# Moving the x2 scratch store from SP copies to GpSimd indirect scatters with row numbers

A Trainium2 kernel in raw Bass, reviewed for correctness before it was run.

## The reference

~~~python
import numpy as np
import jax
import jax.numpy as jnp
def _softmax(x, axis=-1):
    return jax.nn.softmax(x, axis=axis)
def _gelu(x):
    return jax.nn.gelu(x, approximate=True)
def _silu(x):
    return jax.nn.silu(x)
def _sigmoid(x):
    return jax.nn.sigmoid(x)
def _layernorm(x, axis=-1, eps=1e-05):
    m = jnp.mean(x, axis=axis, keepdims=True)
    v = jnp.var(x, axis=axis, keepdims=True)
    return (x - m) / jnp.sqrt(v + eps)
def _scatter_add(tgt, idx, src, axis=0):
    return tgt.at[idx].add(src)
def _segment_sum(src, seg, n):
    return jax.ops.segment_sum(src, seg, n)
kernel_name = 'mk_xattn_ffn_d1_seqx_r4_e16a37'
def setup_inputs(seed: int=0):
    np.random.seed(seed)
    _w = jnp.asarray
    def _rec_inputs():
        import jax
        import jax.numpy as jnp
        _rk = jax.random.key(seed)
        x = -0.0002928 + 1 * jax.random.normal(jax.random.fold_in(_rk, 1), (128, 128, 256), jnp.float32)
        _lenS = 128 - jax.random.randint(jax.random.fold_in(_rk, 7), (128,), 0, max(1, 128 // 4) + 1, jnp.int32)
        _lenS2 = 128 - jax.random.randint(jax.random.fold_in(_rk, 8), (128,), 0, max(1, 128 // 4) + 1, jnp.int32)
        _ctx_1024P = jax.random.normal(jax.random.fold_in(_rk, 11), (128, 16, 256), jnp.float32)
        _ctx_1024c = jax.random.dirichlet(jax.random.fold_in(_rk, 511), 0.3 * jnp.ones((16,), jnp.float32), (128, 128))
        _ctx_1024t = jnp.einsum('bsk,bkd->bsd', _ctx_1024c, _ctx_1024P)
        _ctx_1024t = _ctx_1024t * jax.lax.rsqrt(jnp.mean(jnp.square(_ctx_1024t)) + 1e-12) * 0.953939
        ctx_1024 = -1.39393e-06 + 0.999914 * (_ctx_1024t + 0.3 * jax.random.normal(jax.random.fold_in(_rk, 611), (128, 128, 256), jnp.float32))
        return (x, ctx_1024)
    x, ctx_1024 = _rec_inputs()
    def _L0_xattn_setup():
        import jax, jax.numpy as jnp
        import numpy as np
        B, T, D, H = (2, 512, 256, 16)
        DH = D // H
        key = jax.random.key(seed)
        ks = jax.random.split(key, 11)
        s = 1.0 / np.sqrt(D)
        return {'q': jax.random.normal(ks[0], (B, T, D), jnp.float32), 'k': jax.random.normal(ks[1], (B, T, D), jnp.float32), 'v': jax.random.normal(ks[2], (B, T, D), jnp.float32), 'wq_w': jax.random.normal(ks[3], (D, D), jnp.float32) * s, 'wq_b': jnp.zeros((D,), jnp.float32), 'wk_w': jax.random.normal(ks[4], (D, D), jnp.float32) * s, 'wk_b': jnp.zeros((D,), jnp.float32), 'wv_w': jax.random.normal(ks[5], (D, D), jnp.float32) * s, 'wv_b': jnp.zeros((D,), jnp.float32), 'wo_w': jax.random.normal(ks[6], (D, D), jnp.float32) * s, 'wo_b': jnp.zeros((D,), jnp.float32)}
    _L0_xattn_all = _L0_xattn_setup()
    _L0_xattn_in = {k: v for k, v in _L0_xattn_all.items() if k in ('wq_w', 'wq_b', 'wk_w', 'wk_b', 'wv_w', 'wv_b', 'wo_w', 'wo_b')}
    del _L0_xattn_all
    def _L0_ffn_setup():
        import jax, jax.numpy as jnp
        import numpy as np
        B, T, D, E, H = (8, 512, 256, 8, 64)
        LN_EPS = 1e-05
        key = jax.random.key(seed)
        ks = jax.random.split(key, 4)
        return {'x': jax.random.normal(ks[0], (B, T, D), dtype=jnp.float32), 'Wg': jax.random.normal(ks[1], (E, D), dtype=jnp.float32) * 0.02, 'ln_scale': jnp.ones((E, D), dtype=jnp.float32), 'ln_bias': jnp.zeros((E, D), dtype=jnp.float32), 'W1': jax.random.normal(ks[2], (E, D, H), dtype=jnp.float32) * 0.02, 'b1': jnp.zeros((E, H), dtype=jnp.float32), 'W2': jax.random.normal(ks[3], (E, H, D), dtype=jnp.float32) * 0.02, 'b2': jnp.zeros((E, D), dtype=jnp.float32)}
    _L0_ffn_all = _L0_ffn_setup()
    _L0_ffn_in = {k: v for k, v in _L0_ffn_all.items() if k in ('Wg', 'ln_scale', 'ln_bias', 'W1', 'b1', 'W2', 'b2')}
    del _L0_ffn_all
    return {'x': x, 'ctx_1024': ctx_1024, 'L0_xattn_wq_w': _L0_xattn_in['wq_w'], 'L0_xattn_wq_b': _L0_xattn_in['wq_b'], 'L0_xattn_wk_w': _L0_xattn_in['wk_w'], 'L0_xattn_wk_b': _L0_xattn_in['wk_b'], 'L0_xattn_wv_w': _L0_xattn_in['wv_w'], 'L0_xattn_wv_b': _L0_xattn_in['wv_b'], 'L0_xattn_wo_w': _L0_xattn_in['wo_w'], 'L0_xattn_wo_b': _L0_xattn_in['wo_b'], 'L0_ffn_Wg': _L0_ffn_in['Wg'], 'L0_ffn_ln_scale': _L0_ffn_in['ln_scale'], 'L0_ffn_ln_bias': _L0_ffn_in['ln_bias'], 'L0_ffn_W1': _L0_ffn_in['W1'], 'L0_ffn_b1': _L0_ffn_in['b1'], 'L0_ffn_W2': _L0_ffn_in['W2'], 'L0_ffn_b2': _L0_ffn_in['b2']}
def reference(x, ctx_1024, L0_xattn_wq_w, L0_xattn_wq_b, L0_xattn_wk_w, L0_xattn_wk_b, L0_xattn_wv_w, L0_xattn_wv_b, L0_xattn_wo_w, L0_xattn_wo_b, L0_ffn_Wg, L0_ffn_ln_scale, L0_ffn_ln_bias, L0_ffn_W1, L0_ffn_b1, L0_ffn_W2, L0_ffn_b2):
    import jax
    import jax.numpy as jnp
    def _L0_xattn_ref(q, k, v, wq_w, wq_b, wk_w, wk_b, wv_w, wv_b, wo_w, wo_b):
        import jax, jax.numpy as jnp
        import numpy as np
        B, T, D, H = (2, 512, 256, 16)
        DH = D // H
        b, t, d = q.shape
        wq = (q @ wq_w.T + wq_b).reshape(b, t, H, DH)
        wk = (k @ wk_w.T + wk_b).reshape(b, t, H, DH)
        wv = (v @ wv_w.T + wv_b).reshape(b, t, H, DH)
        scores = jnp.einsum('bthd,bshd->bhts', wq, wk) / jnp.sqrt(jnp.float32(DH))
        probs = jax.nn.softmax(scores, axis=-1)
        attn = jnp.einsum('bhts,bshd->bthd', probs, wv)
        attn = attn.reshape(b, t, d)
        return attn @ wo_w.T + wo_b
    def _L0_ffn_ref(x, Wg, ln_scale, ln_bias, W1, b1, W2, b2):
        import jax, jax.numpy as jnp
        import numpy as np
        B, T, D, E, H = (8, 512, 256, 8, 64)
        LN_EPS = 1e-05
        Bs, Ts, Ds = x.shape
        xt = x.reshape(Bs * Ts, Ds)
        logits = xt @ Wg.T
        top1 = jnp.argmax(logits, axis=-1)
        mu = jnp.mean(xt, axis=-1, keepdims=True)
        var = jnp.mean(jnp.square(xt - mu), axis=-1, keepdims=True)
        xhat = (xt - mu) * jax.lax.rsqrt(var + LN_EPS)
        n_experts = Wg.shape[0]
        def body(y, p):
            s_e, b_e, w1, bb1, w2, bb2, eid = p
            h = jax.nn.gelu((xhat * s_e + b_e) @ w1 + bb1, approximate=False)
            out = h @ w2 + bb2
            mask = (top1 == eid)[:, None].astype(out.dtype)
            return (y + mask * out, None)
        y0 = jnp.zeros_like(xt)
        y, _ = jax.lax.scan(body, y0, (ln_scale, ln_bias, W1, b1, W2, b2, jnp.arange(n_experts)))
        return y.reshape(Bs, Ts, Ds)
    x = x + _L0_xattn_ref(_layernorm(x, axis=-1), ctx_1024, ctx_1024, L0_xattn_wq_w, L0_xattn_wq_b, L0_xattn_wk_w, L0_xattn_wk_b, L0_xattn_wv_w, L0_xattn_wv_b, L0_xattn_wo_w, L0_xattn_wo_b)
    x = x + _L0_ffn_ref(_layernorm(x, axis=-1), L0_ffn_Wg, L0_ffn_ln_scale, L0_ffn_ln_bias, L0_ffn_W1, L0_ffn_b1, L0_ffn_W2, L0_ffn_b2)
    return x
_drawn_inputs = setup_inputs
def setup_inputs(seed=0):
    import zlib
    import numpy as np
    out = dict(_drawn_inputs(seed))
    spreads = {'L0_xattn_wq_b': (0.0, 0.327),
     'L0_xattn_wk_b': (0.0, 2.0),
     'L0_xattn_wv_b': (0.0, 0.1),
     'L0_xattn_wo_b': (0.0, 0.1),
     'L0_ffn_ln_scale': (1.0, 0.6),
     'L0_ffn_ln_bias': (0.0, 2.0),
     'L0_ffn_b1': (0.0, 0.8),
     'L0_ffn_b2': (0.0, 0.1)}
    factors = {}
    for name, (base, spread) in spreads.items():
        noise = np.random.default_rng([zlib.crc32(name.encode()), seed]).standard_normal(out[name].shape)
        drawn = base * np.exp(spread * noise) if base else spread * noise
        out[name] = jnp.asarray(drawn.astype(out[name].dtype))
    for name, factor in factors.items():
        out[name] = (out[name] * factor).astype(out[name].dtype)
    return out
~~~

## The kernel before

This version passed the check below.

Parts that the change does not touch are left out, as marked.

~~~python
from contextlib import ExitStack
import concourse.bass as bass
from concourse import mybir
F32 = mybir.dt.float32
F32R = mybir.dt.float32r
BF16 = mybir.dt.bfloat16
ALU = mybir.AluOpType
ACT = mybir.ActivationFunctionType
AX_X = mybir.AxisListType.X
P = 128
EPS = 1e-5
FAR = -float(2**30)
def at(per_group, group, k):
    return group * per_group + k
def wait(engine, semaphore, value):
    if value > 0:
        engine.wait_ge(semaphore, value)
def xattn_moe(nc, x, ctx_in, wq, bq, wk, bk, wv, bv, wo, bo, wg, ln_s, ln_b, w1, b1, w2, b2, out):
    BATCH, T, D = x.shape
    E, _, HID = w1.shape
    DH = 16
    H = D // DH
    C = D // P
    HC = H // C
    GB = 4
    GT = GB * T
    GROUPS = BATCH // GB
    UNITS = GB * C
    MC = E * HID // P
    LAST = GROUPS - 1
    EC = P // HID
    assert T == P and D == 256 and GROUPS % 2 == 0 and GROUPS > 4 and GROUPS * GB == BATCH
    Q_PARTS = (0, 0, 0, 1, 1, 2)
    K_PARTS = (0, 1, 2, 0, 1, 0)
    NPROD = len(Q_PARTS)
    KP = NPROD * DH
    PACK = 16 * NPROD
    EP = 32
    HP = 2 * DH
    ITEMS = 10
    x_v = x.rearrange("(g b) t d -> g t b d", b=GB)
    c_v = ctx_in.rearrange("(g b) t d -> g t b d", b=GB)
    out_v = out.rearrange("(g b) t d -> g t b d", b=GB)
    x2_dram = nc.dram_tensor("x2_scratch", [BATCH, T, D], F32, kind="Internal").ap()
    x2_v = x2_dram.rearrange("(g b) t d -> g t b d", b=GB)
    with ExitStack() as stack:
        def sb(name, shape, dt=F32):
            return stack.enter_context(nc.sbuf_tensor(name, shape, dt))
        def sem(name):
            return stack.enter_context(nc.semaphore(name))
        ident = sb("ident", [P, P])
        ident_bf = sb("ident_bf", [P, P], BF16)
        ones_row = sb("ones_row", [1, P])
        far_sel = sb("far_sel", [E, MC * EC, HID], BF16)
        wqT, wkT, wvT, woT = ([sb(n + part, [P, C, D]) for part in ("_hi", "_lo")] for n in ("wqT", "wkT", "wvT", "woT"))
        w1_hi, w1_lo = (sb(n, [P, C, E, HID]) for n in ("w1_hi", "w1_lo"))
        w2_hi, w2_lo = (sb(n, [P, MC, D]) for n in ("w2_hi", "w2_lo"))
        rows = sb("rows", [3 * C + MC, P])
        rows_h = sb("rows_h", [2 * C, P])
        cols = sb("cols", [P, 3 * C + MC])
        erows = sb("erows", [3 * E, D])
        ecols = sb("ecols", [P, C, 3 * E])
        wg_pad = sb("wg_pad", [P, C, EP])
        c1 = sb("c1", [P, MC])
        bo_row = sb("bo_row", [1, D])
        bo_all = sb("bo_all", [P, D])
        b2f = sb("b2f", [3 * EP, D])
        b2r = sb("b2r", [3 * EP, D])
        b2p = sb("b2p", [3 * EP, D], BF16)
        rank = sb("rank", [P, E])
        xin = [sb(f"xin{n}", [P, GB, D]) for n in range(2)]
        cin = sb("cin", [P, GB, D])
        stats = sb("stats", [P, GB, 6])
        mv = sb("mv", [P, GB, 2])
        ve = sb("ve", [P, GB])
        rstd = sb("rstd", [P, GB])
        rstd2 = sb("rstd2", [P, GB])
        neg_half = sb("neg_half", [P, GB])
        neg_one = sb("neg_one", [P, GB])
        neg_mean = sb("neg_mean", [P, GB])
        shift = sb("shift", [P, GB])
        eps = sb("eps", [P, GB])
        xn = sb("xn", [P, GB, D])
        xT = [sb("xT" + part, [P, C, GT]) for part in ("_hi", "_lo")]
        cT = [sb("cT" + part, [P, C, GT]) for part in ("_hi", "_lo")]
        z32 = [sb("q32", [P, C, GT]), sb("k32", [P, C, GT])]
        parts = [sb("q_parts", [P, 3, C, GT], BF16), sb("k_parts", [P, 3, C, GT], BF16)]
        packed = [[sb(f"{z}_packed{n}", [P, H, GT], BF16) for n in range(2)] for z in "qk"]
        v1 = [sb(f"v{n}", [P, GB, H, HP]) for n in range(2)]
        xb = [sb(f"xb{n}", [P, GB, D]) for n in range(2)]
        negmax = [sb(f"negmax{n}", [P, HC]) for n in range(2)]
        negmax_p = [sb(f"negmax_p{n}", [P, 2 * HC], BF16) for n in range(2)]
        negmaxT = [sb(f"negmaxT{n}", [2 * HC, P], BF16) for n in range(2)]
        pT = [sb(f"pT{n}", [P, HC * P]) for n in range(2)]
        w1s = pT[1][:].rearrange("p (c e h) -> p c e h", c=C, e=E)
        w2s = pT[0][:].rearrange("p (m d) -> p m d", m=MC)
        recip = sb("recip", [P, H])
        uvT = sb("uvT", [P, 512])
        attn = sb("attn", [P, H, DH])
        aT = [[sb(f"aT{n}{part}", [P, C, P]) for part in ("_hi", "_lo")] for n in range(2)]
        SPLIT = ((0, 0), (0, 1), (1, 0))
        def rows_of(packed_n):
            return packed_n[:, :, :].rearrange("p h t -> p (h t)").bitcast(F32).rearrange("p (m t) -> p m t", t=GT)
        hT_hi, hT_lo = ([rows_of(packed[0][n])[:, k * MC:(k + 1) * MC, :] for n in range(2)] for k in range(2))
        xhT_hi, xhT_lo = ([rows_of(packed[1][n])[:, k * C:(k + 1) * C, :] for n in range(2)] for k in range(2))
        xhT = z32
        hidden32 = [pT[m // 2][:, m % 2 * GT:(m % 2 + 1) * GT] for m in range(MC)]
        logitT = sb("logitT", [P, P])
        top = sb("top", [P, GB])
        hit = sb("hit", [P, GB, E])
        first = sb("first", [P, GB, E])
        onehot = sb("onehot", [P, GB, 3, EP], BF16)
        onehotT = [sb(f"onehotT{n}", [3 * EP, GT], BF16) for n in range(2)]
        offhotT = [sb(f"offhotT{n}", [3 * EP, GT], BF16) for n in range(2)]
        def psum(name, shape, dt=F32):
            return stack.enter_context(nc.psum_tensor(name, shape, dt))
        s_ps = psum("s_ps", [P, 2 * 512])
        st_ps = psum("st_ps", [P, 2 * 512])
        pv_ps = psum("pv_ps", [P, 512])
        t_ps = psum("t_ps", [P, 512])
        pp_ps = [psum(f"pp_ps{n}", [P, 512]) for n in range(2)]
        pv = pv_ps[:].rearrange("p (h d) -> p h d", h=H)
        attnT_ps = t_ps[:, 0:D]
        maxT_ps = t_ps[0:2 * HC, D:D + P // 2].bitcast(BF16)
        def slot(m, j):
            return j * C + m
        Y_BANK = (0, 1, 0, 0)
        def y_ps(b):
            return pp_ps[Y_BANK[b]][:, 0:D]
        def later(n, u, units):
            n, u = n + (u + units) // UNITS, (u + units) % UNITS
            return (n, u) if n <= LAST else None
        s_small, s_w, s_wf = sem("small_loaded"), sem("weights_loaded"), sem("ffn_weights_loaded")
        s_const, s_wt, s_wtc = sem("constants"), sem("weight_transposed"), sem("weight_kept")
        s_b2z, s_wl, s_pad, s_bo = (sem(n) for n in ("b2_cleared", "weight_lo_done", "pad_rows_cleared", "bo_kept"))
        s_set, s_pc = sem("dve_setup"), sem("pool_constant_step")
        s_rowh = sem("bias_rows_by_head")
        ld_x, ld_c = [sem(f"x_loaded{n}") for n in range(2)], sem("ctx_loaded")
        st_x2 = [sem(f"x2_stored{n}") for n in range(2)]
        pk = [[sem(f"{z}_packed_done{n}") for n in range(2)] for z in "qk"]
        s_bn, s_mv, s_ve, s_nm, s_rstd, s_shift, s_xn, s_xb = (sem(n) for n in (
            "bn_stats_done", "mean_var_done", "var_eps_done", "neg_mean_done", "rstd_done", "shift_done", "xn_done",
            "xb_done"))
        ld_mx = [sem(f"max_rows_loaded{n}") for n in range(2)]
        s_tl = sem("transposed_lo_done")
        s_pp, s_pe = sem("projection_in_psum"), sem("projection_kept")
        s_r, s_mid, s_lo = sem("remainder_done"), sem("mid_done"), sem("lo_done")
        s_s, s_red, s_hi, s_mp, s_mt, s_mte, s_st, s_exp, s_pv, s_rc, s_nrm = (sem(n) for n in (
            "scores_ready", "max_done", "max_hi_done", "max_parts_done", "max_transposed", "max_kept",
            "scoresT_ready", "exp_done", "pv_ready", "recip_done", "attn_normed"))
        s_uv, s_tpv = sem("pvT_kept"), sem("pv_transposed")
        s_at, s_ath, s_ate = sem("attn_transposed"), sem("attnT_hi_done"), sem("attnT_kept")
        s_y, s_x2 = sem("wo_ready"), sem("x2_done")
        CONSTS = 4 + E + 1 + 2 + 1 + 1
        SETUP_DVE = C + 7 + 4
        SLICES = [((1, 5),), ((1, 6),), ((1, 7),), ((1, 8),), ((1, 9),), ((2, 0), (2, 1)), ((2, 2), (2, 3)), ((2, 4),)]
        def turned_at(n, u):
            n, b = (n, u // 2 - 1 - (u + 1) % 2) if u > 2 else (n - 1, GB - 2 + (u + 1) // 2)
            return (n, b) if n >= 0 else None
        NR = 3 * C + MC
        def by_head(t):
            return t.rearrange("p c (m d h) -> p (c m) h d", m=C, h=HC)
        def in_bank(ps, by_heads):
            return ps[:].rearrange("p (k h d) -> p k h d", k=C * C, h=HC) if by_heads else ps[:]
        weight_banks = []
        for dst in (wqT, wkT):
            weight_banks.append((by_head(dst[0][:]).bitcast(F32R), C * D, True))
        for dst in (wvT, woT):
            weight_banks.append((dst[0][:].rearrange("p c d -> p (c d)").bitcast(F32R), C * D, False))
        BANKS = len(weight_banks) + 2
        f_ld = [sem(f"ffn_x2_loaded{n}") for n in range(2)]
        f_st = [sem(f"ffn_out_stored{n}") for n in range(2)]
        (f_bn, f_mv, f_v1, f_r1, f_v2, f_v3, f_v4, f_r2, f_r12, f_xn) = (sem("ffn_" + n) for n in (
            "bn_stats", "mean_var", "var_eps", "rstd1", "var2a", "var2", "var2_eps", "rstd2", "rstd12", "xhat"))
        (f_tr, f_tre, f_g, f_gk, f_oh, f_ot, f_ote, f_h, f_he, f_y, f_out) = (sem("ffn_" + n) for n in (
            "xhatT_in_psum", "xhatT_kept", "logits_ready", "routing_step", "onehot_done", "onehotT_in_psum",
            "onehotT_kept", "hidden_in_psum", "hidden_kept", "out_in_psum", "out_done"))
        f_hh, f_hl, f_xh, f_xl, f_cp = (sem("ffn_" + n) for n in (
            "hidden_hi_done", "hidden_lo_done", "xhatT_hi_done", "xhatT_lo_done", "x2_copied"))
        f_gl, f_gle = sem("ffn_logitsT_in_psum"), sem("ffn_logitsT_kept")
        GK = 5
        tr_ps = pp_ps
# ... lines 183 to 185 left out
        g_ps = t_ps[:, P:P + GB * EP].rearrange("p (b e) -> p b e", e=EP)[:, :, 0:E]
        onehotT_ps = pv_ps[0:3 * EP, 0:GT // 2].bitcast(BF16)
        def ffn_load(sp, n):
            src = x2_v[n]
            wait(sp, f_xn, at(GB, n - 2, GB))
            wait(sp, f_cp, at(1, n - 2, 1))
            sp.dma_start(xin[n % 2][:], src).then_inc(f_ld[n % 2], 16)
        def ffn_sync(sp):
            def store(n):
                dst = out_v[n]
                sp.wait_ge(f_out, at(GB, n, GB))
                sp.dma_start(dst, xb[n % 2][:]).then_inc(f_st[n % 2], 16)
            def group(n):
                if n + 2 <= LAST:
                    ffn_load(sp, n + 2)
                store(n)
            for n in range(GROUPS):
                group(n)
            for n in range(2):
                sp.wait_ge(f_st[n], 8 * GROUPS)
        def ffn_pool(pool):
            g = nc.gpsimd
            def norm(n):
                one = at(1, n, 1)
                pool.wait_ge(f_mv, at(GB, n, GB))
                g.tensor_tensor(ve[:], mv[:, :, 1], eps[:], ALU.add).then_inc(f_v1, 1)
                pool.wait_ge(f_v1, one)
                g.tensor_tensor(rstd[:], ve[:], neg_half[:], ALU.pow).then_inc(f_r1, 1)
                pool.wait_ge(f_r1, one)
                g.tensor_tensor(ve[:], mv[:, :, 1], rstd[:], ALU.mult).then_inc(f_v2, 1)
                pool.wait_ge(f_v2, one)
                g.tensor_tensor(rstd2[:], ve[:], rstd[:], ALU.mult).then_inc(f_v3, 1)
                pool.wait_ge(f_v3, one)
                g.tensor_tensor(ve[:], rstd2[:], eps[:], ALU.add).then_inc(f_v4, 1)
                pool.wait_ge(f_v4, one)
                g.tensor_tensor(rstd2[:], ve[:], neg_half[:], ALU.pow).then_inc(f_r2, 1)
                pool.wait_ge(f_r2, one)
                g.tensor_tensor(rstd[:], rstd[:], rstd2[:], ALU.mult).then_inc(f_r12, 1)
            def lo_of_xT(n):
                pool.wait_ge(f_xh, at(C, n, C))
                g.tensor_tensor(xhT_lo[n % 2][:, 1, :].bitcast(F32R), xhT[n % 2][:, 1, :], xhT_hi[n % 2][:, 1, :],
                                ALU.subtract).then_inc(f_xl, 1)
            norm(0)
            norm(1)
            lo_of_xT(0)
            def group(n):
                more = n < LAST
                if n + 2 <= LAST:
                    norm(n + 2)
                if more:
                    lo_of_xT(n + 1)
            for n in range(GROUPS):
                group(n)
        def ffn_act(act):
            a = nc.scalar
            def keep_xT(n, c):
                act.wait_ge(f_tr, at(C, n, c + 1))
                a.copy(xhT[n % 2][:, c, :], tr_ps[c][:]).then_inc(f_tre, 1)
            def keep_onehot(n):
                act.wait_ge(f_ot, at(1, n, 1))
                a.activation(offhotT[n % 2][:], onehotT_ps, ACT.Copy, bias=-1.0).then_inc(f_ote, 1)
            def gelu(n, m):
                act.wait_ge(f_h, at(MC, n, m + 1))
                wait(act, f_hl, at(MC, n - 1, m + 1))
                a.activation(hidden32[m], h_ps[m % 2], ACT.Gelu, bias=c1[:, m:m + 1]).then_inc(f_he, 1)
            def copy(n):
                act.wait_ge(f_ld[n % 2], (n // 2 + 1) * 16)
                wait(act, f_st[n % 2], (n // 2) * 16)
                a.copy(xb[n % 2][:], xin[n % 2][:]).then_inc(f_cp, 1)
            for c in range(C):
                keep_xT(0, c)
            act.wait_ge(st_x2[0], 8 * GROUPS)
            copy(0)
            def group(n):
                keep_onehot(n)
                for m in range(MC):
                    gelu(n, m)
                    if m == 1:
                        a.copy(onehotT[n % 2][:], onehotT_ps)
                    if m == 1 and n < LAST:
                        if n == 0:
                            act.wait_ge(st_x2[1], 8 * GROUPS)
                        copy(n + 1)
                if n < LAST:
                    for c in range(C):
                        keep_xT(n + 1, c)
            for n in range(GROUPS):
                group(n)
        def ffn_stats_of(dve, n):
            v = nc.vector
            dve.wait_ge(f_ld[n % 2], (n // 2 + 1) * 16)
            for b in range(GB):
                v.bn_stats(stats[:, b, :], xin[n % 2][:, b, :]).then_inc(f_bn, 1)
            for b in range(GB):
                count = at(GB, n, b + 1)
                dve.wait_ge(s_const, 1)
                dve.wait_ge(f_bn, count)
                v.bn_aggr(mv[:, b, :], stats[:, b, :]).then_inc(f_mv, 1)
        def ffn_normalise(dve, n):
            v = nc.vector
            dve.wait_ge(f_r12, at(1, n, 1))
            wait(dve, f_tr, at(C, n - 1, C))
            for b in range(GB):
                v.tensor_scalar(xn[:, b, :], xin[n % 2][:, b, :], mv[:, b, 0:1], rstd[:, b:b + 1],
                                ALU.subtract, ALU.mult).then_inc(f_xn, 1)
        def ffn_dve(dve):
            v = nc.vector
            def route(n):
                dve.wait_ge(f_g, at(1, n, 1))
                lg = g_ps
                topb = top[:].unsqueeze(2).broadcast_to([P, GB, E])
                v.tensor_reduce(top[:], lg, AX_X, ALU.max).then_inc(f_gk, 1)
                dve.wait_ge(f_gk, at(GK, n, 1))
                v.tensor_tensor(hit[:], lg, topb, ALU.is_equal).then_inc(f_gk, 1)
                dve.wait_ge(f_gk, at(GK, n, 2))
# ... lines 301 to 312 left out
            def add(n, b):
                dve.wait_ge(f_y, at(GB, n, b + 1))
                if b == 0:
                    dve.wait_ge(f_cp, at(1, n, 1))
                xr = xb[n % 2][:, b, :]
                v.tensor_tensor(xr, xr, o_ps[b % 2], ALU.add).then_inc(f_out, 1)
            def split_hidden(n, m):
# ... lines 320 to 334 left out
            def group(n):
# ... lines 336 to 351 left out
                add(n, 3)
            for n in range(GROUPS):
                group(n)
        def ffn_pe(pe):
# ... lines 356 to 396 left out
            def output(n, b):
# ... lines 398 to 406 left out
                t.matmul(o, onehotT[n % 2][:, tok], b2p[:], start=False, stop=True).then_inc(f_y, 1)
            pe.wait_ge(s_x2, GROUPS * GB)
            for c in range(C):
                turn(0, c)
            gate(0)
            turn_logits(0)
            def group(n):
                more = n < LAST
                hidden(n, 0)
                turn_onehot(n)
                hidden(n, 1)
                mask(n, 0)
                mask(n, 1)
                for m in range(2, MC):
                    hidden(n, m)
                    mask(n, m)
                if more:
                    for c in range(C):
                        turn(n + 1, c)
                for b in range(GB):
                    output(n, b)
                    if b == 1 and more:
                        gate(n + 1)
                    if b == 2 and more:
                        turn_logits(n + 1)
            for n in range(GROUPS):
                group(n)
        def set_one_rows(engine, n):
            engine.memset(packed[1][n][KP:KP + 2, :, :].rearrange("p h t -> p (h t)"), 1.0).then_inc(s_pad, 1)
        block = stack.enter_context(nc.Block())
        @block.sync
        def _(sp):
            def load_x(g):
                src = x_v[g]
                wait(sp, s_xb, at(1, g - 2, 1))
                sp.dma_start(xin[g % 2][:], src).then_inc(ld_x[g % 2], 16)
            def load_c(g):
                wait(sp, s_pp, at(ITEMS, g - 1, 4))
                sp.dma_start(cin[:], c_v[g]).then_inc(ld_c, 16)
            def store_x2(g):
                dst = x2_v[g]
                wait(sp, s_x2, at(GB, g, GB))
                sp.dma_start(dst, xb[g % 2][:]).then_inc(st_x2[g % 2], 16)
            def pack(g, z, part):
                if part == 0:
                    sp.wait_ge(s_pe, at(ITEMS, g, 6 + 2 * z))
                elif part == 1:
                    sp.wait_ge(s_mid, at(2, g, z + 1))
                else:
                    sp.wait_ge(s_lo, at(2, g, z + 1))
                for i, which in enumerate((Q_PARTS, K_PARTS)[z]):
                    if which == part:
                        sp.dma_start(packed[z][g % 2][i:KP:NPROD, :, :].rearrange("d (h c) t -> d h (c t)", c=C),
                                     parts[z][:, part, :, :].rearrange("p c t -> p (c t)")).then_inc(pk[z][g % 2], 16)
            def load_max(n, u):
                tok = slice(u // C * T, (u // C + 1) * T)
                sp.wait_ge(s_mte, at(UNITS, n, u + 1))
                sp.dma_start(packed[0][n % 2][KP:KP + 2, u % C:H:C, tok], negmaxT[u % 2][:]).then_inc(ld_mx[u % 2], 16)
            for v, t in ((wq, xn[:, 0:C, :]), (wk, xn[:, C:2 * C, :]),
                         (wv, z32[0][:, 0, :].rearrange("p (c d) -> p c d", c=C)),
                         (wo, z32[0][:, 1, :].rearrange("p (c d) -> p c d", c=C))):
                sp.dma_start(t, v.rearrange("(c p) d -> p c d", p=P)).then_inc(s_w, 16)
            load_x(0)
            load_c(0)
            for n, v in enumerate((bq, bk, bv)):
                sp.dma_start(rows[n * C:(n + 1) * C, :], v.rearrange("(c p) -> c p", p=P)).then_inc(s_small, 16)
            sp.dma_start(rows[3 * C:3 * C + MC, :], b1.rearrange("(m e) h -> m (e h)", e=EC)).then_inc(s_small, 16)
            for n, v in enumerate((wg, ln_s, ln_b)):
                sp.dma_start(erows[n * E:(n + 1) * E, :], v).then_inc(s_small, 16)
            sp.dma_start(bo_row[:], bo.rearrange("(a d) -> a d", a=1)).then_inc(s_small, 16)
            sp.wait_ge(s_b2z, 1)
            for k in range(3):
                sp.dma_start(b2f[k * EP:k * EP + E, :], b2).then_inc(s_small, 16)
            for c in range(C):
                sp.dma_start(w1s[:, c, :, :], w1[:, c * P:(c + 1) * P, :].rearrange("e p h -> p e h")).then_inc(s_wf, 16)
            sp.dma_start(w2s, w2.rearrange("e h d -> (e h) d").rearrange("(m p) d -> p m d", p=P)).then_inc(s_wf, 16)
            load_x(1)
            load_c(1)
            for part in range(3):
                for z in range(2):
                    pack(0, z, part)
            load_x(2)
            for u in range(2):
                load_max(0, u)
            def group(g):
                if g + 2 <= LAST:
                    load_c(g + 2)
                if later(g, 0, 2):
                    load_max(*later(g, 0, 2))
                if g < LAST:
                    pack(g + 1, 0, 0)
                if later(g, 1, 2):
                    load_max(*later(g, 1, 2))
                if g < LAST:
                    pack(g + 1, 0, 1)
                if later(g, 2, 2):
                    load_max(*later(g, 2, 2))
                if g < LAST:
                    pack(g + 1, 0, 2)
                    pack(g + 1, 1, 0)
                if g > 0:
                    store_x2(g - 1)
                if later(g, 3, 2):
                    load_max(*later(g, 3, 2))
                if g < LAST:
                    pack(g + 1, 1, 1)
                if later(g, 4, 2):
                    load_max(*later(g, 4, 2))
                if g < LAST:
                    pack(g + 1, 1, 2)
                if later(g, 5, 2):
                    load_max(*later(g, 5, 2))
                if g + 3 <= LAST:
                    load_x(g + 3)
                if later(g, 6, 2):
                    load_max(*later(g, 6, 2))
                if later(g, 7, 2):
                    load_max(*later(g, 7, 2))
            for n in range(GROUPS):
                group(n)
            for n in range(2):
                sp.wait_ge(s_xb, GROUPS - 1 + n)
                sp.wait_ge(st_x2[n], 16)
                ffn_load(sp, n)
            store_x2(LAST)
            for n in range(2):
                sp.wait_ge(st_x2[n], 8 * GROUPS)
            ffn_sync(sp)
        @block.gpsimd
        def _(pool):
            g = nc.gpsimd
            g.memset(ident[:], 0.0).then_inc(s_pc, 1)
            g.memset(far_sel[:], 0.0).then_inc(s_pc, 1)
            g.memset(neg_half[:], -0.5).then_inc(s_const, 1)
            g.memset(eps[:], EPS).then_inc(s_const, 1)
            g.memset(neg_one[:], -1.0).then_inc(s_const, 1)
            g.memset(ones_row[:], 1.0).then_inc(s_const, 1)
            for e in range(E):
                g.memset(rank[:, e:e + 1], float(E - e)).then_inc(s_const, 1)
            pool.wait_ge(s_pc, 2)
            g.affine_select(out=ident[:], in_=ident[:], compare_op=ALU.not_equal, fill=1.0, base=0,
                            pattern=[[-1, P]], channel_multiplier=1).then_inc(s_pc, 1)
            g.affine_select(out=far_sel[:], in_=far_sel[:], compare_op=ALU.not_equal, fill=-FAR, base=0,
                            pattern=[[-1, MC * EC], [0, HID]], channel_multiplier=1).then_inc(s_const, 1)
            for n in range(2):
                g.memset(v1[n][:], 1.0).then_inc(s_const, 1)
            pool.wait_ge(s_pc, 3)
            g.tensor_copy(ident_bf[:], ident[:]).then_inc(s_const, 1)
            def norm(n):
                pool.wait_ge(s_mv, at(GB, n, GB))
                g.tensor_tensor(ve[:], mv[:, :, 1], eps[:], ALU.add).then_inc(s_ve, 1)
                wait(pool, s_xn, at(GB, n - 1, GB))
                pool.wait_ge(s_ve, at(1, n, 1))
                g.tensor_tensor(rstd[:], ve[:], neg_half[:], ALU.pow).then_inc(s_rstd, 1)
                g.tensor_tensor(neg_mean[:], mv[:, :, 0], neg_one[:], ALU.mult).then_inc(s_nm, 1)
                pool.wait_ge(s_rstd, at(1, n, 1))
                pool.wait_ge(s_nm, at(1, n, 1))
                g.tensor_tensor(shift[:], neg_mean[:], rstd[:], ALU.mult).then_inc(s_shift, 1)
            def lo(n, z):
                pool.wait_ge(s_mid, at(2, n, z + 1))
                g.tensor_tensor(parts[z][:, 2, :, :], z32[z][:], parts[z][:, 1, :, :], ALU.subtract).then_inc(s_lo, 1)
            def residual(n):
                pool.wait_ge(s_xn, at(GB, n, GB))
                wait(pool, st_x2[n % 2], (n // 2) * 16)
                for b in range(GB):
                    last = g.tensor_tensor(xb[n % 2][:, b, :], xin[n % 2][:, b, :], bo_all[:], ALU.add)
                last.then_inc(s_xb, 1)
            norm(0)
            pool.wait_ge(s_bo, 1)
            residual(0)
            norm(1)
            for z in range(2):
                lo(0, z)
            def group(n):
                if n < LAST:
                    lo(n + 1, 0)
                if n + 2 <= LAST:
                    norm(n + 2)
                if n < LAST:
                    lo(n + 1, 1)
                    residual(n + 1)
            for n in range(GROUPS):
                group(n)
            ffn_pool(pool)
        @block.scalar
        def _(act):
            a = nc.scalar
            def keep_max(n, u):
                act.wait_ge(s_mt, at(UNITS, n, u + 1))
                wait(act, ld_mx[u % 2], 16 * at(UNITS // 2, n, u // 2))
                a.copy(negmaxT[u % 2][:], maxT_ps).then_inc(s_mte, 1)
            def keep_pvT(n, b):
                act.wait_ge(s_pv, at(UNITS, n, C * (b + 1)))
                wait(act, s_tpv, at(GB, n, b))
                a.copy(uvT[:], pv_ps[:]).then_inc(s_uv, 1)
            def item(n, k):
                act.wait_ge(s_pp, at(ITEMS, n, k + 1))
                ps = pp_ps[k % 2]
                if k < 4:
                    last = a.copy((xT, cT)[k // 2][0][:, k % 2, :].bitcast(F32R), ps[:])
                elif k < 8:
                    z, m = (k - 4) // 2, k % 2
                    if m == 0:
                        wait(act, pk[z][(n - 1) % 2], ((n - 1) // 2 + 1) * PACK)
                    bias = cols[:, z * C + m:z * C + m + 1]
                    last = a.activation(parts[z][:, 0, m, :], ps[:], ACT.Identity, bias=bias)
                else:
                    b = 2 * (k - 8)
                    last = a.copy(v1[n % 2][:, b:b + 2, :, 0:DH],
                                  ps[:].rearrange("p (b h d) -> p b h d", b=2, d=DH))
                last.then_inc(s_pe, 1)
            def normalise(n):
                act.wait_ge(s_shift, at(1, n, 1))
                wait(act, s_pp, at(ITEMS, n - 1, 2))
                for b in range(GB):
                    a.activation(xn[:, b, :], xin[n % 2][:, b, :], ACT.Identity, bias=shift[:, b:b + 1],
                                 scale=rstd[:, b:b + 1]).then_inc(s_xn, 1)
            def keep_attn(n, b):
                act.wait_ge(s_at, at(GB, n, b + 1))
                wait(act, s_y, at(GB, n, b - 1))
                a.copy(aT[b % 2][0][:].bitcast(F32R), attnT_ps.rearrange("p (c t) -> p c t", c=C)).then_inc(s_ath, 1)
            def mid(n, z):
                act.wait_ge(s_r, at(4, n, 2 * z + 2))
                a.copy(parts[z][:, 1, :, :], z32[z][:]).then_inc(s_mid, 1)
            def exp(n, u):
                act.wait_ge(s_st, at(UNITS, n, u + 1))
                wait(act, s_pv, at(UNITS, n, u - 1))
                a.activation(pT[u % 2][:], st_ps[:], ACT.Exp, scale=DH ** -0.5).then_inc(s_exp, 1)
            for k, (dst, width, by_heads) in enumerate(weight_banks):
                act.wait_ge(s_wt, k + 1)
                a.copy(dst, in_bank(pp_ps[k % 2], by_heads)).then_inc(s_wtc, 1)
            act.wait_ge(s_small, 16 * 11)
            a.copy(rows_h[:].rearrange("r (d h) -> r d h", h=HC),
                   rows[0:2 * C, :].rearrange("r (h d) -> r d h", h=HC)).then_inc(s_rowh, 1)
            act.wait_ge(s_wt, 5)
            a.copy(cols[:, 0:2 * C], pp_ps[0][:, NR:NR + 2 * C])
            a.copy(cols[:, 2 * C:NR], pp_ps[0][:, 2 * C:NR]).then_inc(s_wtc, 1)
            act.wait_ge(s_wt, 6)
            a.copy(ecols[:].rearrange("p c e -> p (c e)"), pp_ps[1][:, 0:C * 3 * E]).then_inc(s_wtc, 1)
            act.wait_ge(s_bo, 1)
            normalise(0)
            for k in range(ITEMS):
# ... lines 649 to 653 left out
            for k in range(5):
                item(1, k)
            act.wait_ge(s_set, SETUP_DVE)
            for u in range(2):
                keep_max(0, u)
            def group(n):
                more, more2 = n < LAST, n + 2 <= LAST
                for u in range(UNITS):
# ... lines 662 to 692 left out
                    if more2 and u == 7:
                        item(n + 2, 4)
            for n in range(GROUPS):
                group(n)
            keep_attn(LAST, GB - 2)
            keep_pvT(LAST, GB - 1)
            keep_attn(LAST, GB - 1)
            ffn_act(act)
        @block.vector
        def _(dve):
# ... lines 703 to 752 left out
            def residual(n, b):
                dve.wait_ge(s_y, at(GB, n, b + 1))
                if b == 0:
                    dve.wait_ge(s_xb, at(1, n, 1))
                xr = xb[n % 2][:, b, :]
                v.tensor_tensor(xr, xr, y_ps(b), ALU.add).then_inc(s_x2, 1)
            v.memset(b2f[:], 0.0).then_inc(s_b2z, 1)
            v.memset(onehot[:].rearrange("p b k e -> p (b k e)"), 0.0).then_inc(s_const, 1)
# ... lines 761 to 814 left out
            def group(n):
                more, more2 = n < LAST, n + 2 <= LAST
                for u in range(UNITS):
# ... lines 818 to 845 left out
                    if not more and u == 6:
                        dve.wait_ge(s_pp, ITEMS * (GROUPS - 1) + 2)
                        ffn_normalise(dve, 0)
                    if not more and u == 7:
                        ffn_stats_of(dve, 1)
            for n in range(GROUPS):
                group(n)
            rest_of_attn(LAST, GB - 2)
# ... lines 854 to 859 left out
        def _(pe):
# ... lines 861 to 913 left out
            def project_out(n, b):
                pe.wait_ge(s_ath, at(GB, n, b + 1))
                wait(pe, s_x2, at(GB, n, b))
                if b == 0 and n + 1 <= LAST:
                    pe.wait_ge(s_pe, at(ITEMS, n + 1, 9))
# ... lines 919 to 931 left out
            def item(n, k):
# ... lines 933 to 942 left out
                if k in (0, 3, 6, 8):
                    wait(pe, s_x2, at(GB, n - 2, {0: 1, 3: 2, 6: 3, 8: 4}[k]))
                if k < 4:
                    for b in range(GB):
# ... lines 947 to 1045 left out
            def group(n):
                for u in range(0, UNITS, 2):
                    even(n, u)
                    odd(n, u + 1)
            for n in range(GROUPS):
                group(n)
            project_out(LAST, GB - 2)
            values(LAST, UNITS - 1)
            turn_pv(LAST, GB - 1)
            turn_attn(LAST, GB - 1, None)
            project_out(LAST, GB - 1)
            ffn_pe(pe)
_INS = ['x', 'ctx_1024'] + ['L0_xattn_' + n for n in ('wq_w', 'wq_b', 'wk_w', 'wk_b', 'wv_w', 'wv_b', 'wo_w', 'wo_b')] + \
    ['L0_ffn_' + n for n in ('Wg', 'ln_scale', 'ln_bias', 'W1', 'b1', 'W2', 'b2')]
def kernel(**inputs):
    import numpy as _np
    import concourse.bacc as _bacc
    from concourse import mybir as _mybir
    from concourse.bass_utils import run_bass_kernel_spmd as _run
    nc = _bacc.Bacc("TRN2", target_bir_lowering=False, num_devices=1)
    arrays, args = {}, []
    for name in _INS:
        a = _np.ascontiguousarray(inputs[name])
        arrays[f"in_{name}_dram"] = a
        args.append(nc.dram_tensor(f"in_{name}_dram", a.shape, _mybir.dt.from_np(a.dtype), kind="ExternalInput").ap())
    shape = inputs["x"].shape
    args.append(nc.dram_tensor("out_0_dram", shape, _mybir.dt.float32, kind="ExternalOutput").ap())
# ... lines 1073 to 1076 left out
~~~

## The change

The attention half writes its residual stream x2 to a DRAM scratch that the FFN half reads back. The change takes this store off the sync queue and issues it from GpSimd as four indirect scatters per group, one per batch element. Destination rows come from an iota table `row_of`, and `element_offset` selects the group. The `st_x2` waits are scaled by `GB` because each group now completes four DMAs instead of one.

~~~diff
--- before.py
+++ after.py
@@ -42,8 +42,9 @@
     c_v = ctx_in.rearrange("(g b) t d -> g t b d", b=GB)
     out_v = out.rearrange("(g b) t d -> g t b d", b=GB)
     x2_dram = nc.dram_tensor("x2_scratch", [BATCH, T, D], F32, kind="Internal").ap()
     x2_v = x2_dram.rearrange("(g b) t d -> g t b d", b=GB)
+    x2_rows = x2_dram.rearrange("a t d -> (a t) d")
     with ExitStack() as stack:
         def sb(name, shape, dt=F32):
             return stack.enter_context(nc.sbuf_tensor(name, shape, dt))
         def sem(name):
@@ -86,8 +87,9 @@
         z32 = [sb("q32", [P, C, GT]), sb("k32", [P, C, GT])]
         parts = [sb("q_parts", [P, 3, C, GT], BF16), sb("k_parts", [P, 3, C, GT], BF16)]
         packed = [[sb(f"{z}_packed{n}", [P, H, GT], BF16) for n in range(2)] for z in "qk"]
         v1 = [sb(f"v{n}", [P, GB, H, HP]) for n in range(2)]
+        row_of = sb("row_of", [P, GB], mybir.dt.uint32)
         xb = [sb(f"xb{n}", [P, GB, D]) for n in range(2)]
         negmax = [sb(f"negmax{n}", [P, HC]) for n in range(2)]
         negmax_p = [sb(f"negmax_p{n}", [P, 2 * HC], BF16) for n in range(2)]
         negmaxT = [sb(f"negmaxT{n}", [2 * HC, P], BF16) for n in range(2)]
@@ -140,8 +142,9 @@
         pk = [[sem(f"{z}_packed_done{n}") for n in range(2)] for z in "qk"]
         s_bn, s_mv, s_ve, s_nm, s_rstd, s_shift, s_xn, s_xb = (sem(n) for n in (
             "bn_stats_done", "mean_var_done", "var_eps_done", "neg_mean_done", "rstd_done", "shift_done", "xn_done",
             "xb_done"))
+        s_row = sem("row_numbers_done")
         ld_mx = [sem(f"max_rows_loaded{n}") for n in range(2)]
         s_tl = sem("transposed_lo_done")
         s_pp, s_pe = sem("projection_in_psum"), sem("projection_kept")
         s_r, s_mid, s_lo = sem("remainder_done"), sem("mid_done"), sem("lo_done")
@@ -253,9 +256,9 @@
                 wait(act, f_st[n % 2], (n // 2) * 16)
                 a.copy(xb[n % 2][:], xin[n % 2][:]).then_inc(f_cp, 1)
             for c in range(C):
                 keep_xT(0, c)
-            act.wait_ge(st_x2[0], 8 * GROUPS)
+            act.wait_ge(st_x2[0], 8 * GB * GROUPS)
             copy(0)
             def group(n):
                 keep_onehot(n)
                 for m in range(MC):
@@ -263,9 +266,9 @@
                     if m == 1:
                         a.copy(onehotT[n % 2][:], onehotT_ps)
                     if m == 1 and n < LAST:
                         if n == 0:
-                            act.wait_ge(st_x2[1], 8 * GROUPS)
+                            act.wait_ge(st_x2[1], 8 * GB * GROUPS)
                         copy(n + 1)
                 if n < LAST:
                     for c in range(C):
                         keep_xT(n + 1, c)
@@ -442,12 +445,8 @@
                 sp.dma_start(xin[g % 2][:], src).then_inc(ld_x[g % 2], 16)
             def load_c(g):
                 wait(sp, s_pp, at(ITEMS, g - 1, 4))
                 sp.dma_start(cin[:], c_v[g]).then_inc(ld_c, 16)
-            def store_x2(g):
-                dst = x2_v[g]
-                wait(sp, s_x2, at(GB, g, GB))
-                sp.dma_start(dst, xb[g % 2][:]).then_inc(st_x2[g % 2], 16)
             def pack(g, z, part):
                 if part == 0:
                     sp.wait_ge(s_pe, at(ITEMS, g, 6 + 2 * z))
                 elif part == 1:
@@ -503,10 +502,8 @@
                     load_max(*later(g, 2, 2))
                 if g < LAST:
                     pack(g + 1, 0, 2)
                     pack(g + 1, 1, 0)
-                if g > 0:
-                    store_x2(g - 1)
                 if later(g, 3, 2):
                     load_max(*later(g, 3, 2))
                 if g < LAST:
                     pack(g + 1, 1, 1)
@@ -525,13 +522,12 @@
             for n in range(GROUPS):
                 group(n)
             for n in range(2):
                 sp.wait_ge(s_xb, GROUPS - 1 + n)
-                sp.wait_ge(st_x2[n], 16)
+                sp.wait_ge(st_x2[n], 16 * GB)
                 ffn_load(sp, n)
-            store_x2(LAST)
             for n in range(2):
-                sp.wait_ge(st_x2[n], 8 * GROUPS)
+                sp.wait_ge(st_x2[n], 8 * GB * GROUPS)
             ffn_sync(sp)
         @block.gpsimd
         def _(pool):
             g = nc.gpsimd
@@ -566,28 +562,39 @@
                 pool.wait_ge(s_mid, at(2, n, z + 1))
                 g.tensor_tensor(parts[z][:, 2, :, :], z32[z][:], parts[z][:, 1, :, :], ALU.subtract).then_inc(s_lo, 1)
             def residual(n):
                 pool.wait_ge(s_xn, at(GB, n, GB))
-                wait(pool, st_x2[n % 2], (n // 2) * 16)
+                wait(pool, st_x2[n % 2], (n // 2) * 16 * GB)
                 for b in range(GB):
                     last = g.tensor_tensor(xb[n % 2][:, b, :], xin[n % 2][:, b, :], bo_all[:], ALU.add)
                 last.then_inc(s_xb, 1)
+            def store_x2(n):
+                wait(pool, s_x2, at(GB, n, GB))
+                for b in range(GB):
+                    g.indirect_dma_start(x2_rows, bass.IndirectOffsetOnAxis(ap=row_of[:, b:b + 1], axis=0),
+                                         xb[n % 2][:, b, :], None,
+                                         element_offset=n * GT * D).then_inc(st_x2[n % 2], 16)
+            g.iota(row_of[:], [[T, GB]], base=0, channel_multiplier=1).then_inc(s_row, 1)
             norm(0)
             pool.wait_ge(s_bo, 1)
             residual(0)
             norm(1)
             for z in range(2):
                 lo(0, z)
+            pool.wait_ge(s_row, 1)
             def group(n):
                 if n < LAST:
                     lo(n + 1, 0)
+                if n > 0:
+                    store_x2(n - 1)
                 if n + 2 <= LAST:
                     norm(n + 2)
                 if n < LAST:
                     lo(n + 1, 1)
                     residual(n + 1)
             for n in range(GROUPS):
                 group(n)
+            store_x2(LAST)
             ffn_pool(pool)
         @block.scalar
         def _(act):
             a = nc.scalar
~~~

## The check

The check is the build for the chip, then a run in the instruction-level simulator with its race detector on. The run must end, and the outputs must be finite and agree with the reference within bounds. The ways it can end:

A. it passes
B. a data race: two accesses to the same memory (SBUF, PSUM or DRAM) that nothing orders, a PSUM bank conflict among them
C. a semaphore race: a wait that different increments can meet, or an increment or clear that is not ordered with a wait and can change what the wait sees
D. deadlock or hang: instructions wait on each other for ever, whether the build finds the cycle, the simulator stops, or the run times out
E. NaN or inf turns up in an output or on the way
F. wrong values: finite, but they differ from the reference by more than the check allows
G. a read of memory that was never written or still holds another tile's data, or an access out of bounds
H. the build refuses the kernel: no space, an operand or instruction that the hardware rules do not allow, or a check of the builder such as low-precision accumulation
I. the chip stops the program with an error

## The review, before the run

**Order on the Pool queue (highest risk).** The old `store_x2` sat on SP, where nothing but DMAs and their waits queued behind it. On Pool, its wait holds back all later Pool work.

- Steady state: group n issues `lo(n+1,0)`, then `store_x2(n-1)` with `wait(pool, s_x2, at(GB, n, GB))`, whose argument gives 4n. `norm(n+2)`, `lo(n+1,1)` and `residual(n+1)` follow. `turned_at` puts the last project_out of group n-1 near u = 2 of group n. PE's `item(n+1,8)` at u = 3 needs the same count, and the first item of n+2 comes at u = 5. So norm(n+2) is delayed, but this looks feasible. ACT's exact place for `normalise` is not shown.

- Tail: after the loop Pool runs `store_x2(LAST)` and then `ffn_pool(pool)`. With GROUPS = 32 and LAST = 31, the store waits for s_x2 >= 31*4+4 = 128. Only DVE's `residual` raises s_x2, once per batch element, so 128 needs residual(31,3).

- DVE in group 31 has `if not more and u == 6:` followed by `ffn_normalise(dve, 0)`, which begins with `dve.wait_ge(f_r12, at(1, n, 1))`, that is f_r12 >= 1. The only increment of f_r12 is the last instruction of the FFN `norm`, which is called only inside `ffn_pool`. That is behind the store's wait on Pool.

- residual(31,3) cannot precede u = 6 on DVE. It needs s_y = 128 from `project_out(LAST, GB - 1)`. PE issues that after its loop, after `values(LAST, UNITS - 1)` and `turn_attn(LAST, GB - 1, None)`. DVE's own `rest_of_attn(LAST, GB - 2)` also stands after its loop.

- The cycle is closed. Pool waits for DVE's 128th s_x2 while DVE waits for Pool's first f_r12. Earlier, SP issued `ffn_load` for groups 0 and 1 before the last store, and Pool went straight from its last group into `ffn_pool`, so the FFN overlap worked. The change keeps the overlap on DVE but puts the final store in front of the work that the overlap needs.

- PE, ACT and SP then stall too. SP stops at `sp.wait_ge(st_x2[n], 8 * GB * GROUPS)` for n = 1, with 15*64 = 960 of 1024.

**Semaphore counts.** Each group adds 4*16 = 64 to st_x2, and each parity has 16 groups, so the final value is 1024 = `8 * GB * GROUPS`. `residual(n)` waits for (n//2)*64, exactly the stores issued on that parity. Store n comes after residual(n), so two groups never mix on one semaphore. SP's wait for 64 needs all four DMAs of the first store. Safe.

**Data ordering.** The store waits for all four DVE adds into xb. Its reuse by `residual(n+2)` waits for the completed store. The FFN reads of x2 groups 0 and 1 wait for 64, and later groups come after the full counts. `row_of` is written once and is ordered by `pool.wait_ge(s_row, 1)`. A race report is possible only if the detector treats each scatter as writing the whole scratch tensor.

**Indices.** row_of[p,b] = b*128 + p, and `element_offset` n*512*256 moves by n*512 rows. This equals row (4n+b)*128 + t of `x2_v`. Rows are unique within a DMA, as the Trainium skill's "DMA: Bandwidth & Descriptors" page requires of a scatter. The largest row is 31*512 + 511 = 16383, in bounds.

**Space and types.** `row_of` costs 16 bytes per partition. The listed tensors come to about 203 KiB, below the roughly 208 KiB that the Trainium skill's "SBUF — State Buffer" page gives as usable. Source and destination are both fp32, so there is no cast. The builder's acceptance of `element_offset` and a uint32 iota cannot be proved from the code shown.

**Numerics.** The stored values are unchanged.

**Least trust:** `store_x2(LAST)` ahead of `ffn_pool(pool)`.

A 4%, B 5%, C 2%, D 82%, E 0.5%, F 1%, G 1%, H 4%, I 0.5%.
Forecast: D.

## The result

The version deadlocked.

~~~text
DeadlockException: Deadlock detected!
simulate(): machine quiescent with 45 timeline(s) still parked — deadlock:
  core 0 I-11219: parked on SemWait { wait: SyncWait { sync_type: semaphore, id: 169, ant_name: Some("ffn_rstd12"), wait_mode: sem_ge_imm, wait_value: Some(1), wait_reg: None }, receive_overhead_ns: 7 }
  core 0 I-11220: parked on DeviceAcquire { device: Engine { engine: DVE, component: WAIT_STAGE }, role: OTHER, parts: DeviceParts { mask: 65535, mode: 0 } }
  core 0 I-11221: parked on DeviceAcquire { device: Engine { engine: DVE, component: WAIT_STAGE }, role: OTHER, parts: DeviceParts { mask: 65535, mode: 0 } }
  core 0 I-11222: parked on DeviceAcquire { device: Engine { engine: DVE, component: WAIT_STAGE }, role: OTHER, parts: DeviceParts { mask: 65535, mode: 0 } }
  core 0 I-11224: parked on DeviceAcquire { device: Engine { engine: DVE, component: WAIT_STAGE }, role: OTHER, parts: DeviceParts { mask: 65535, mode: 0 } }
  core 0 I-11226: parked on DeviceAcquire { device: Engine { engine: DVE, component: WAIT_STAGE }, role: OTHER, parts: DeviceParts { mask: 65535, mode: 0 } }
  core 0 I-1293: parked on SemWait { wait: SyncWait { sync_type: semaphore, id: 117, ant_name: Some("x2_stored1"), wait_mode: sem_ge_imm, wait_value: Some(1024), wait_reg: None }, receive_overhead_ns: 0 }
  core 0 I-2488: parked on SemWait { wait: SyncWait { sync_type: semaphore, id: 156, ant_name: Some("x2_done"), wait_mode: sem_ge_imm, wait_value: Some(128), wait_reg: None }, receive_overhead_ns: 8 }
  core 0 I-26878: parked on DeviceAcquire { device: Engine { engine: PE, component: WAIT_STAGE }, role: OTHER, parts: DeviceParts { mask: 65535, mode: 0 } }
  core 0 I-26878: parked on SemWait { wait: SyncWait { sync_type: semaphore, id: 149, ant_name: Some("attn_normed"), wait_mode: sem_ge_imm, wait_value: Some(127), wait_reg: None }, receive_overhead_ns: 29 }
  core 0 I-26879: parked on DeviceAcquire { device: Engine { engine: PE, component: WAIT_STAGE }, role: OTHER, parts: DeviceParts { mask: 65535, mode: 0 } }
  core 0 I-26880: parked on DeviceAcquire { device: Engine { engine: PE, component: WAIT_STAGE }, role: OTHER, parts: DeviceParts { mask: 65535, mode: 0 } }
  core 0 I-26881: parked on DeviceAcquire { device: Engine { engine: PE, component: WAIT_STAGE }, role: OTHER, parts: DeviceParts { mask: 65535, mode: 0 } }
  core 0 I-26882: parked on DeviceAcquire { device: Engine { engine: PE, component: WAIT_STAGE }, role: OTHER, parts: DeviceParts { mask: 65535, mode: 0 } }
[cut]
~~~

## The repair

A later version passed the same check. Against the failing version:

~~~diff
--- before.py
+++ after.py
@@ -200,19 +200,19 @@
                 sp.dma_start(dst, xb[n % 2][:]).then_inc(f_st[n % 2], 16)
             def group(n):
                 if n + 2 <= LAST:
                     ffn_load(sp, n + 2)
                 store(n)
             for n in range(GROUPS):
                 group(n)
             for n in range(2):
                 sp.wait_ge(f_st[n], 8 * GROUPS)
-        def ffn_pool(pool):
+        def ffn_pool(pool, store_x2):
             g = nc.gpsimd
             def norm(n):
                 one = at(1, n, 1)
                 pool.wait_ge(f_mv, at(GB, n, GB))
                 g.tensor_tensor(ve[:], mv[:, :, 1], eps[:], ALU.add).then_inc(f_v1, 1)
                 pool.wait_ge(f_v1, one)
                 g.tensor_tensor(rstd[:], ve[:], neg_half[:], ALU.pow).then_inc(f_r1, 1)
                 pool.wait_ge(f_r1, one)
                 g.tensor_tensor(ve[:], mv[:, :, 1], rstd[:], ALU.mult).then_inc(f_v2, 1)
@@ -224,18 +224,19 @@
                 g.tensor_tensor(rstd2[:], ve[:], neg_half[:], ALU.pow).then_inc(f_r2, 1)
                 pool.wait_ge(f_r2, one)
                 g.tensor_tensor(rstd[:], rstd[:], rstd2[:], ALU.mult).then_inc(f_r12, 1)
             def lo_of_xT(n):
                 pool.wait_ge(f_xh, at(C, n, C))
                 g.tensor_tensor(xhT_lo[n % 2][:, 1, :].bitcast(F32R), xhT[n % 2][:, 1, :], xhT_hi[n % 2][:, 1, :],
                                 ALU.subtract).then_inc(f_xl, 1)
             norm(0)
             norm(1)
+            store_x2(LAST)
             lo_of_xT(0)
             def group(n):
                 more = n < LAST
                 if n + 2 <= LAST:
                     norm(n + 2)
                 if more:
                     lo_of_xT(n + 1)
             for n in range(GROUPS):
                 group(n)
@@ -587,20 +588,19 @@
                 if n > 0:
                     store_x2(n - 1)
                 if n + 2 <= LAST:
                     norm(n + 2)
                 if n < LAST:
                     lo(n + 1, 1)
                     residual(n + 1)
             for n in range(GROUPS):
                 group(n)
-            store_x2(LAST)
-            ffn_pool(pool)
+            ffn_pool(pool, store_x2)
         @block.scalar
         def _(act):
             a = nc.scalar
             def keep_max(n, u):
                 act.wait_ge(s_mt, at(UNITS, n, u + 1))
                 wait(act, ld_mx[u % 2], 16 * at(UNITS // 2, n, u // 2))
                 a.copy(negmaxT[u % 2][:], maxT_ps).then_inc(s_mte, 1)
             def keep_pvT(n, b):
                 act.wait_ge(s_pv, at(UNITS, n, C * (b + 1)))
~~~

## Which parts matter

Each of these was run through the same check:

- the repair without its part at lines 233 to 233 (from `lo_of_xT(0)`) of the failing version: deadlocked, as before

## Why

The cause is the order of two calls on the Pool queue at the end of the GpSimd block:

`store_x2(LAST)`
`ffn_pool(pool)`

The store begins with `wait(pool, s_x2, at(GB, n, GB))`. With LAST = 31 and GB = 4 this is s_x2 >= 31*4 + 4 = 128. Everything in `ffn_pool`, including its `norm(0)`, stands behind that wait.

On DVE, the last group of the attention loop contains `if not more and u == 6:` and then `ffn_normalise(dve, 0)`. That call starts with `dve.wait_ge(f_r12, at(1, n, 1))`, which is f_r12 >= 1 for n = 0. The only increment of f_r12 is the last instruction of the FFN `norm` on Pool.

In code order, the holder of f_r12 is `norm(0)` on Pool, after the store. The holder of the 128th s_x2 is DVE's `residual(31, 3)`, which depends on work behind u == 6. The chain is as follows.

- `residual(31, 3)` waits for s_y >= 128, which belongs to `project_out(LAST, GB - 1)`. PE issues that after its loop.
- PE is parked before it, on `attn_normed` >= 127. If the counter steps once per batch element, this is 31*4 + 3, batch element 2 of group 31, that is GB - 2.
- DVE has `rest_of_attn(LAST, GB - 2)` after its loop, so behind the blocked `ffn_normalise`. Its body is not printed, nor is the DVE instruction that raises `attn_normed` for this batch element; that this instruction too stands behind the blocked `ffn_normalise` is inferred from PE being parked at 127.

Pool waits for DVE through PE, and DVE waits for Pool. The tool shows the wait at each link: `ffn_rstd12` at 1, `attn_normed` at 127 and `x2_done` at 128. PE's `pe.wait_ge(s_x2, GROUPS * GB)` also asks for 128, but it stands later than PE's parked instruction, so the parked `x2_done` wait is Pool's.

The entry `x2_stored1` at 1024 is a consequence. The odd groups 1 to 29 give 15*64 = 960, and group 31's 64 never come. SP waits for the rest after issuing both early FFN loads.

Before the change, SP issued those loads and only then the last store, while Pool went straight from its loop into `ffn_pool`. No Pool work the overlap needed stood behind the store.

The repair passes `store_x2` into `ffn_pool` and calls `store_x2(LAST)` after `norm(0)` and `norm(1)`. `norm(0)` raises f_r12, so DVE leaves u == 6. `ffn_stats_of(dve, 1)` at u == 7 then feeds `norm(1)`. After that Pool may wait for 128 without holding anything DVE needs to get there. This cures the cycle; no wait is weakened.

The other limit of the position also follows from the code. `norm(2)` needs group 2's statistics, hence `ffn_load(sp, 2)`, which SP issues only after x2_stored1 reaches 1024. The store must therefore precede `norm(2)`.

The run without the inserted line deadlocked. The early call was still gone in that run, so nothing issued the last store and x2_stored1 could not reach 1024. It shows that the store is needed, but it does not test its position. Its message is not printed.

The new signature and call only carry the function. The iota, `element_offset`, `x2_rows` and the scaled counts are in the passing version unchanged and have nothing to do with the fault.

The evidence does not settle whether `norm(1)` must also precede the store, or whether the store may follow `lo_of_xT(0)`. Neither was run.

## On a chip

The kernel would hang on a chip too, since the cycle lies in fixed per-engine instruction order and semaphore values, not in anything only the simulator enforces. This rests on the code and on the Trainium skill's page "Debugging Trainium Hangs", which lists an unsatisfiable set of semaphore waits among the causes of a kernel hang; no chip run is shown.

## The review in hindsight

The forecast was right, and the step that decided it was following the semaphore that DVE waits on inside the attention loop. The review noted that f_r12's only increment is "called only inside `ffn_pool`. That is behind the store's wait on Pool", and computed the store's wait as 128. The tool's waits on `ffn_rstd12` at 1, `x2_done` at 128 and `x2_stored1` at 1024 are the ones it named, and its 960 of 1024 fits.

One link was loose. "residual(31,3) cannot precede u = 6 on DVE" was supported by PE's code order and, separately, by `rest_of_attn(LAST, GB - 2)` standing after DVE's loop. The dependency of PE on DVE that joins them was not stated. The tool points to it: PE is parked on `attn_normed` at 127, though the DVE instruction that raises that semaphore is among the lines left out.

The steady-state delay on Pool was closed only with "looks feasible". The run reached the last group, which bears that out.

## What to carry to other kernels

When a blocking store moves to another engine's queue, list everything that stands behind it in that queue and ask whether its own wait depends on any of it. Check the last trip and the hand-over between phases separately, because work of the next phase may already have been pulled into the last trip on another engine. A place that works in every steady trip can still close a cycle in the tail. When placing the moved call, find both limits: what must be issued before it, and what needs its completion.
